# A change to a kernel

A Trainium2 kernel in raw Bass. Each change is traced through the code before it is run; then its result is given, and at the end why.

## The inputs

The reference program's inputs, by name, type and shape:

~~~text
x: float32 [12500, 32]
src: int32 [200000]
dst: int32 [200000]
edge_attr_3: float32 [200000, 3]
edge_attr_5: float32 [200000, 5]
edge_type_86: int32 [200000]
edge_weight1: float32 [200000, 1]
L0_gnn_W: float32 [6, 8, 8]
L1_gnn_weight: float32 [16, 32, 32]
L1_gnn_w_comp: float32 [86, 16]
L1_gnn_self_loop_weight: float32 [32, 32]
L1_gnn_A1_w: float32 [32, 32]
L1_gnn_A1_b: float32 [32]
L1_gnn_A2_w: float32 [32, 32]
L1_gnn_A2_b: float32 [32]
L1_gnn_rel_emb: float32 [86, 32]
~~~

## The kernel

This version passes the check below. Parts that the changes do not touch are left out, as marked.

~~~python
import concourse.bass as bass
from concourse import mybir
from contextlib import ExitStack
import numpy as np
F32 = mybir.dt.float32
I32 = mybir.dt.int32
I16 = mybir.dt.int16
U8 = mybir.dt.uint8
BF16 = mybir.dt.bfloat16
F32R = mybir.dt.float32r
ALU = mybir.AluOpType
ACT = mybir.ActivationFunctionType
AX_X = mybir.AxisListType.X
N, F = 12500, 32
E = 200000
NREL, NBASE = 86, 16
P = 128
M = -(-N // P)
NPAD = M * P
NWIN = NPAD + P
J = 12
GE = P * J
FULL = E // GE
JT = -(-(E - FULL * GE) // P)
NG = FULL + 1
T = FULL * J + JT
EPAD = T * P
WN = 16
JH = J // 2
HW = JH * WN
NCH = 7
MC = M // NCH
NP = [2, 2]
NPM = max(NP)
NS = FULL * NPM
PS = NS // (2 * NPM)
ROUND = 1.5 * 2 ** 23
HALF = 12
MQ = P // F
MU = 3 * MQ
NU = -(-M // MU)
KA = F + 1
KT = KA + NBASE
C0, C1 = 9, 17
PASSES = -(-N // WN)
QS = [[0, 3, 5, 7, 9], [0, 5, 9, 13, 17]]
CQ = [3, 5]
NOWHERE = NWIN + 1
EPS = 1e-5
SUMS0, CENTRED0, SUMS1 = (slice(a * F, (a + 1) * F) for a in range(3))
OUT = [slice(0, 2 * F), SUMS1]
assert NOWHERE < 1 << 15 and NREL <= 1 << 8
assert NCH * MC == M and FULL % 2 == 0 and JT <= JH and PS <= P
def gathers_of_pass(n, q):
    return len(range(q, FULL, 4)) * (J - NP[n]) + (JT if q == FULL % 4 else 0)
class Group:
    def __init__(self, i, r, k):
        self.i, self.r, self.k = i, r, k
        self.b = r % 2
        self.q = r % 4
        self.s = i * 4 + r
        self.tail = isinstance(self.s, int) and self.s == FULL
        self.nj = JT if self.tail else J
    def order(self):
        return self.k * NG + self.s + 1
    def order2(self):
        return self.k * len(range(self.b, NG, 2)) + self.i * 2 + self.r // 2 + 1
    def order4(self):
        return self.k * len(range(self.q, NG, 4)) + self.i + self.r // 4 + 1
    def halves(self):
        return -(-self.nj // JH), min(self.nj, JH) * WN
    def full_order(self):
        return self.k * FULL + self.s + 1
    def full_order2(self):
        return self.k * len(range(self.b, FULL, 2)) + self.i * 2 + self.r // 2 + 1
    def gathers(self, n):
        if self.tail:
            return gathers_of_pass(n, self.q)
        return (self.i + self.r // 4 + 1) * (J - NP[n])
    def gathered_tiles(self, n):
        return self.nj if self.tail else J - NP[n]
    def found_tiles(self, n):
        if self.tail:
            return []
        return [(i, J - NP[n] + i, (self.b * NP[n] + i) % 2, (self.full_order() - 1) * NP[n] + i + 1) for i in range(NP[n])]
def unit(u):
    return slice(u * MU, min((u + 1) * MU, M))
def wait(eng, sem, n):
    if not isinstance(n, int) or n > 0:
        eng.wait_ge(sem, n)
def over_steps(eng, k, body, lag):
    def step(i, r):
        body([Group(i, r - d, k) if not isinstance(i, int) or 0 <= i * 4 + r - d < NG else None for d in range(lag + 1)])
    for t in range(4):
        step(0, t)
    with eng.Fori(0, FULL // 4 - 1) as i:
        for u in range(4):
            step(i, 4 + u)
    for t in range(FULL // 4 * 4, NG + lag):
        step(0, t)
def all_steps(body, lag):
    for s in range(NG + lag):
        body([Group(0, s - d, 0) if 0 <= s - d < NG else None for d in range(lag + 1)])
def build(nc, x, src_t, dst_t, dnext_t, dst, etype, edge, tile_first, tile_last, group_first, group_last, group_of_tile,
          place_first, ramp, cg, w0, w1, a1b, a2, a2b, relT, wcomp, out):
    q_short = nc.dram_tensor("q_short", (NS * P,), I16).ap()
    h_table = [nc.dram_tensor(f"h_table{n}", (NPAD, F), F32).ap() for n in range(2)]
    dst_short = nc.dram_tensor("dst_short", (EPAD,), I16).ap()
    typ_short = nc.dram_tensor("typ_short", (EPAD,), U8).ap()
    p_table = nc.dram_tensor("p_table", (NWIN, 3 * KA), BF16).ap()
    with ExitStack() as ctx:
        def sb(name, shape, dt=F32):
            return ctx.enter_context(nc.sbuf_tensor(name, shape, dt))
        def sem(name):
            return ctx.enter_context(nc.semaphore(name))
        ps = ctx.enter_context(nc.psum_tensor("ps", [P, 8, 512], F32))
        G_ps = ps[:, 0:2, :]
        ex_ps = ps[:, 2:4, :]
        oT_ps = ps[0:2 * F, 4, :]
        o_ps = ps[0:HW, 4, 2 * HW:2 * HW + 4 * F].rearrange("p (h o) -> p h o", h=2)
        win_ps = ps[0:3 * F, 4, 2 * HW + 4 * F:2 * HW + 4 * F + P]
        found_ps = [ps[:, 5 + b, 0:MC * F].rearrange("p (f m) -> p f m", f=F) for b in range(2)]
        S_ps = ps[:, 7, 0:J * WN].rearrange("p (j n) -> p j n", j=J)
        iota_ps = ps[:, 7, J * WN:J * WN + P]
        block_ps = ps[:, 7, J * WN + P:J * WN + P + NCH]
        q_ps = ps[0:PS, 0:2, :].rearrange("p b n -> p (b n)")[:, 0:2 * NPM * P]
        agg_ps = [ps[:, b, 0:MC * F].rearrange("p (m f) -> p m f", f=F) for b in range(2)]
        hT_ps = [ps[:, 2 + b, 0:MU // MQ * P] for b in range(2)]
        p_ps = [ps[:, 4 + b, 0:MU * KA] for b in range(2)]
        ramp_sb = sb("ramp_sb", [P, P + 2])
        iota_row, iota_col, node_in_tile = ramp_sb[:, 0:P], ramp_sb[:, P:P + 1], ramp_sb[0:HW, P + 1:P + 2]
        ident = sb("ident", [P, P])
        zero = sb("zero", [P, 3 * KA], BF16)
# ... lines 134 to 148 left out
        X = sb("X", [P, M, F])
        H = sb("H", [P, M, F])
        squares = sb("squares", [P, 2, MC, F])
        row_sum = sb("row_sum", [P, M])
        row_var = sb("row_var", [P, M])
# ... lines 154 to 168 left out
        idx = sb("idx", [P, T], I32)
        h_2 = sb("h_2", [P, 2, NCH, F, MC], F32R)
        blocks = sb("blocks", [P, 2, NCH, P], F32R)
        node_all = sb("node_all", [P, NG])
        coef0 = sb("coef0", [P, 2, J, C0])
        dst_b = sb("dst_b", [P, 2, GE], I16)
        typ_b = sb("typ_b", [NREL, 2, GE], U8)
        p_win = sb("p_win", [P, 2, 3, KA], BF16)
        xg = sb("xg", [P, 4, J, F])
        dots = sb("dots", [P, J])
        score = sb("score", [P, J])
# ... lines 180 to 182 left out
        Z = sb("Z", [P, 2, J, C1 * WN])
# ... lines 184 to 189 left out
        spare = scratch[:, 5 * NG + T // 2 + 2:5 * NG + T]
        picked = spare[:, 0:MC * F].bitcast(F32).rearrange("p (f m) -> p f m", f=F)
        spare2 = scratch[:, 5 * NG + T + T // 4 + 2:5 * NG + 2 * T]
        place_in_block = spare2[:, 0:NS].bitcast(F32)
        q_b = spare2[:, NS:NS + NPM * P].bitcast(I16).rearrange("p (b i e) -> p b i e", b=2, i=NPM)
        flat = squares[:].rearrange("p b m f -> p (b m f)")
        R = flat[0:HW, 0:4 * P].rearrange("p (b h n) -> p b h n", b=2, h=2)
# ... lines 197 to 204 left out
        dstT, typT = (flat[:, at + i * J * P // 2:at + (i + 1) * J * P // 2].bitcast(BF16)[0:n].rearrange("p (j e) -> p j e", e=P)
                      for i, n in ((0, P), (1, NREL)))
        q_rows = coef1[:].rearrange("p b j c -> p (b j c)").bitcast(I16)[0:PS, 0:2 * NPM * P]
        span = squares[0:1].rearrange("p b m f -> p (b m f)")[:, 0:NG]
        words = p_left[:].rearrange("p m k -> p (m k)").bitcast(I32)
# ... lines 210 to 236 left out
        class Edge:
            def __init__(self, n):
# ... lines 239 to 241 left out
                self.gathered = [sem(f"gathered{n}_{q}") for q in range(4)]
                self.q_in = [sem(f"q_in{n}_{b}") for b in range(2)]
                self.block_set = sem(f"block_set{n}")
                self.found = sem(f"found{n}")
                self.taken = sem(f"taken{n}")
                self.picked = sem(f"picked{n}")
                self.gather_go = sem(f"gather_go{n}")
                self.load_go = sem(f"load_go{n}")
# ... lines 250 to 264 left out
                self.R_set = sem(f"R_set{n}")
                self.summed = sem(f"summed{n}")
                self.G_set = sem(f"G_set{n}")
                self.projected = sem(f"projected{n}")
# ... lines 269 to 278 left out
        def all_passes(eng, passes, restart=None, finish=None):
            passes(0)
            eng.wait_ge(beyond_set, 1)
            too_far = eng.value_load(beyond[0:1, 0:1], min_val=0, max_val=1)
            with eng.If(too_far):
                if restart:
                    restart()
                with eng.Fori(1, PASSES + 1) as k:
                    passes(k)
                if finish:
                    finish()
        @block.sync
        def _(sp):
            for c in range(NCH):
                sp.dma_start(X[:, c * MC:(c + 1) * MC, :],
                             x.rearrange("(p m) f -> p m f", m=M)[:, c * MC:(c + 1) * MC, :]).then_inc(x_in[c], 16)
            sp.dma_start(idx[:], src_t).then_inc(idx_in, 16)
            sp.dma_start(ramp_sb[:], ramp).then_inc(consts_in, 16)
# ... lines 297 to 310 left out
            def store_h(n, c):
                table = h_table[n].rearrange("(p m) f -> p m f", m=M)
                sp.wait_ge(h_set, n * NCH + c + 1)
                sp.dma_start(table[:, c * MC:(c + 1) * MC, :], h_rows[n][:, c * MC:(c + 1) * MC, :])\
                  .then_inc(h_stored[n], 16)
            def store_p(u):
                table = p_table[0:NPAD, :].rearrange("(p m) k -> p m k", m=M)
                sp.wait_ge(p_set, u + 1)
                sp.dma_start(table[:, unit(u), :], p_rows[:, unit(u)].rearrange("p m a k -> p m (a k)")).then_inc(p_stored, 16)
            def edge_loads(n):
                L = layers[n]
                def tiles(g):
                    return slice(FULL * J, T) if g.tail else bass.ds(g.s * J, J)
                def pass_started(g):
                    if isinstance(g.s, int) and g.s < 2 and not isinstance(g.k, int):
                        sp.wait_ge(L.added, g.k * NG)
                        sp.nop().then_inc(L.load_go, 1)
                        sp.wait_ge(L.moved_on, g.k * (2 + n))
                        sp.nop().then_inc(L.load_go, 1)
                def load_coefs(g):
                    wait(sp, L.Z_set, g.order() * 2 - 4)
                    sp.nop().then_inc(L.load_go, 1)
                    sp.dma_start(coef0[:, g.b, 0:g.nj, :], edge[:, tiles(g), :]).then_inc(L.coef_in[g.b], 16)
                def load_q(g):
                    wait(sp, L.block_set, (g.full_order() - 2) * NP[n])
                    sp.nop().then_inc(L.load_go, 1)
                    sp.dma_start(q_b[:, g.b], q_short[bass.ds(g.s * NPM * P, NPM * P)].rearrange("(i e) -> i e", e=P)
                                 .partition_broadcast(P)).then_inc(L.q_in[g.b], 16)
                def load_rows(g):
                    b, ne = g.b, g.nj * P
                    edges = slice(FULL * GE, EPAD) if g.tail else bass.ds(g.s * GE, GE)
                    wait(sp, L.typT_set, g.order() - 2)
                    sp.nop().then_inc(L.load_go, 1)
                    sp.dma_start(dst_b[:, b, 0:ne], dst_short[edges].partition_broadcast(P)).then_inc(L.rows_in[b], 16)
                    sp.dma_start(typ_b[:, b, 0:ne], typ_short[edges].partition_broadcast(NREL)).then_inc(L.rows_in[b], 16)
                def load_pwin(g):
                    base = sp.value_load(bases[0:1, n, bass.ds(g.s, 1)], min_val=0, max_val=NPAD)
                    wait(sp, L.ex_done, g.order() - 2)
                    sp.nop().then_inc(L.load_go, 1)
                    sp.dma_start(p_win[:, g.b].rearrange("p a k -> p (a k)"), p_table[bass.ds(base, P), :])\
                      .then_inc(L.pwin_in[g.b], 16)
                def early(g, groups):
                    return isinstance(g.s, int) and isinstance(g.k, int) and g.s < groups
                def loads(g):
                    pass_started(g)
                    if not g.tail:
                        load_q(g)
                    if n == 0:
                        load_coefs(g)
                    else:
                        if not early(g, 2):
                            load_rows(g)
                        load_pwin(g)
# ... lines 364 to 387 left out
            for c in range(NCH):
                lo, hi = c * MC, (c + 1) * MC
                sp.wait_ge(out_set, c + 1)
                sp.dma_start(rows[0:112, lo:hi, :], X[0:112, lo:hi, :]).then_inc(out_done, 16)
# ... lines 392 to 398 left out
        def _(pool):
            def edge_gathers(n):
                L = layers[n]
                def gather(g):
                    wait(pool, L.summed, g.order() - 4)
                    pool.nop().then_inc(L.gather_go, 1)
                    for t in range(g.s * J, g.s * J + g.gathered_tiles(n)):
                        pool.indirect_dma_start(
                            xg[:, g.q, t - g.s * J, :], None, h_table[n],
                            bass.IndirectOffsetOnAxis(ap=idx[:, t:t + 1], axis=0)).then_inc(L.gathered[g.q], 16)
                def one_pass(k):
                    if not isinstance(k, int):
                        pool.wait_ge(L.added, k * NG)
                        pool.nop().then_inc(L.gather_go, 1)
                        pool.inc_swdge_sem(L.gathered, [16 * gathers_of_pass(n, q) for q in range(4)], mode="sub")
                        pool.nop().then_inc(L.recounted, 1)
                    for s in range(NG):
                        gather(Group(0, s, k))
# ... lines 417 to 423 left out
        def _(pe):
            def turn_agg(rows, c, used, count, done):
                wait(pe, used, count)
                for m in range(MC):
                    at = c * MC + m
                    last = pe.transpose(agg_ps[c % 2][:, m, :], aggT[rows, at:at + M * (P - 1) + 1:M], ident[rows, rows])
                last.then_inc(done, 1)
            def node_tables(u):
                if u < NU:
                    pe.wait_ge(h_set, NCH + -(-unit(u).stop // MC))
                    wait(pe, hT_set, u - 1)
                    for m in range(0, unit(u).stop - u * MU, MQ):
# ... lines 436 to 447 left out
            def edge_sums(n):
                L = layers[n]
                qs, cq = QS[n], CQ[n]
                no = OUT[n].stop - OUT[n].start
                weights = w0c if n == 0 else w1_sb
                def find_rows(g):
                    for i, j, b, o in g.found_tiles(n):
                        pe.wait_ge(L.block_set, o)
                        wait(pe, L.taken, o - 2)
                        for c in range(NCH):
                            for a in range(2):
                                last = pe.matmul(found_ps[b], blocks[:, b, c, :], h_2[:, a, c],
                                                 start=(c == 0 and a == 0), stop=(c == NCH - 1 and a == 1))
                        last.then_inc(L.found, 1)
                def attention_rows(g):
                    pe.wait_ge(L.dstT_set, g.order())
                    pe.wait_ge(L.typT_set, g.order())
                    pe.wait_ge(L.pwin_in[g.b], g.order2() * 16)
                    wait(pe, L.coef_set, g.order() - 1)
                    for j in range(g.nj):
                        to = ex_ps[:, j // JH, j % JH * KT:j % JH * KT + KT]
                        for a in range(3):
                            pe.matmul(to, typT[:, j, :], rel_3[:, a, :], start=(a == 0), stop=False)
                        for a in range(3):
                            last = pe.matmul(to[:, 0:KA], dstT[:, j, :], p_win[:, g.b, a, :], start=False, stop=(a == 2))
                    last.then_inc(L.ex_done, 1)
                def project(g):
                    hh, w = g.halves()
                    pe.wait_ge(L.G_set, g.order())
                    wait(pe, L.oT_set, g.order() - 1)
                    wait(pe, L.added, g.order() - 1)
                    for c in range(cq):
                        rows = P if c < cq - 1 else F
                        last = pe.matmul(oT_ps[0:no, 0:hh * w], weights[0:rows, c, :], G_sb[0:rows, c, 0:hh, 0:w],
                                         start=(c == 0), stop=(c == cq - 1))
                    last.then_inc(L.projected, 1)
                def turn(g):
                    hh, w = g.halves()
                    pe.wait_ge(L.oT_set, g.order())
                    wait(pe, L.o_set, g.order() - 1)
                    pe.nop().then_inc(L.turn_go, 1)
                    for h in range(hh):
                        last = pe.transpose(o_ps[0:w, h, 0:no], oT_sb[0:no, h, 0:w], ident[0:no, 0:no])
                    last.then_inc(L.turned, 1)
                def place_rows(g):
                    hh, w = g.halves()
                    pe.wait_ge(L.o_set, g.order())
                    pe.wait_ge(L.R_set, g.order())
                    wait(pe, L.added, g.order() - 1)
                    pe.nop().then_inc(L.turn_go, 1)
                    for h in range(hh):
                        last = pe.matmul(win_ps[OUT[n]], o_sb[0:w, h, 0:no], R[0:w, g.b, h, :], start=(h == 0),
                                         stop=(h == hh - 1), tile_position=(0, OUT[n].start))
                    last.then_inc(L.placed, 1)
                def sum_edges(g, back):
                    wait(pe, L.G_set, g.order() - 1)
                    pe.wait_ge(L.gathered[g.q], g.gathers(n) * 16)
                    if not g.tail:
                        pe.wait_ge(L.picked, g.full_order() * NP[n])
                    pe.wait_ge(L.Z_set, g.order() * 2 - 1)
                    for j in range(g.nj):
# ... lines 509 to 511 left out
                        for q in range(4):
                            last = pe.matmul(bank[q * F:(q + 1) * F, 0:qs[q + 1] - qs[q], j % JH, :], xg[:, g.q, j, :],
                                             Z[:, g.b, j, qs[q] * WN:qs[q + 1] * WN], start=True, stop=True,
                                             tile_position=(0, q * F))
                        if j == g.nj - 1:
                            last.then_inc(L.summed, 1)
                        if back and j == min(g.nj, J // 3) - 1:
                            turn(back)
                        if back and j == min(g.nj, 2 * J // 3) - 1:
                            place_rows(back)
                def step(gs):
                    if gs[0]:
                        find_rows(gs[0])
                    if n == 1 and gs[0]:
                        attention_rows(gs[0])
                    if gs[2]:
                        project(gs[2])
                    if gs[1]:
                        sum_edges(gs[1], gs[2])
                    elif gs[2]:
                        turn(gs[2])
                        place_rows(gs[2])
                def one_pass(k):
                    if not isinstance(k, int):
                        pe.wait_ge(L.recounted, k)
                        over_steps(pe, k, step, 2)
                    else:
                        all_steps(step, 2)
                all_passes(pe, one_pass)
# ... lines 541 to 546 left out
            pe.wait_ge(q_of_set, 3)
            for c in range(2 * NPM):
                last = pe.transpose(q_ps[:, c * P:(c + 1) * P], q_of[:, c * PS:(c + 1) * PS], ident[:])
            last.then_inc(q_turned, 1)
# ... lines 551 to 573 left out
        def _(act):
            def node_rows(n, c):
                if c < NCH:
                    act.wait_ge(agg_used if n else centred_set, c + 1)
                    if c >= 2:
                        act.wait_ge(var_set, n * NCH + c - 1)
                    act.activation(squares[:, c % 2], H[:, c * MC:(c + 1) * MC, :], ACT.Square).then_inc(squares_set, 1)
                if c >= 1:
                    act.wait_ge(var_set, n * NCH + c)
                    act.activation(row_std[:, (c - 1) * MC:c * MC], row_var[:, (c - 1) * MC:c * MC], ACT.Sqrt,
                                   bias=eps[:, 0:1], scale=1.0 / F).then_inc(std_set, 1)
            def node_tables(u):
                if u < NU:
                    act.wait_ge(h_turned, u + 1)
                    wait(act, p_mm, u - 1)
                    k, n = min(MQ, M - u * MU) * F, -(-(unit(u).stop - u * MU) // MQ) * P
                    act.activation(hT[0:k, u % 2, 0:n], hT_ps[u % 2][0:k, 0:n], ACT.Copy).then_inc(hT_set, 1)
                if u >= 1:
                    v = u - 1
                    act.wait_ge(p_mm, v + 1)
                    rows = p_ps[v % 2][:, 0:(unit(v).stop - v * MU) * KA].rearrange("p (m k) -> p m k", k=KA)
                    act.activation(p_left[:, unit(v), :], rows, ACT.Copy).then_inc(p_full_set, 1)
                    act.activation(p_rows[:, unit(v), 0, :], rows, ACT.Copy).then_inc(p_high_set, 1)
            def split_rows(n):
                for c in range(NCH):
                    act.wait_ge(cut_set, n * NCH + c + 1)
                    act.activation(h_2[:, 0, c].rearrange("p f m -> p m f"), squares[:, c % 2], ACT.Copy).then_inc(high_set, 1)
            def edge_copies(n):
                L = layers[n]
                cq = CQ[n]
                no = OUT[n].stop - OUT[n].start
                def attention(g):
                    act.wait_ge(L.score_set, g.order())
                    act.activation(score_r[:, 0:g.nj], score[:, 0:g.nj], ACT.Relu).then_inc(L.score_r_set, 1)
                    act.wait_ge(L.score_r_set, g.order())
                    act.activation(att[:, 0:g.nj], score_r[:, 0:g.nj], ACT.Tanh, scale=float(F) ** -0.5)\
                       .then_inc(L.att_set, 1)
                def one_hots(g):
# ... lines 612 to 614 left out
                    dst_1h, typ_1h = (v[:, 0:nj, :].rearrange("p j e -> p (j e)") for v in (dstT, typT))
                    node = node_all[:, FULL:NG] if g.tail else node_all[:, bass.ds(g.s, 1)]
                    act.activation(dst_1h, dst_b[:, b, 0:nj * P], ACT.Abs, bias=node, scale=-1.0).then_inc(L.dst_off_set, 1)
                    act.activation(typ_1h, typ_b[:, b, 0:nj * P], ACT.Abs, bias=iota_col[0:NREL], scale=-1.0)\
# ... lines 619 to 623 left out
                def copy_G(g):
                    hh, w = g.halves()
                    act.wait_ge(L.summed, g.order())
                    wait(act, L.projected, g.order() - 1)
                    bank = G_ps[:, 0:hh, 0:cq * HW].rearrange("p h (c w) -> p h c w", c=cq)
                    to = G_sb[:, 0:cq, 0:hh, 0:w].rearrange("p c h w -> p h c w")
                    act.activation(to[0:F, :, cq - 1, :], bank[0:F, :, cq - 1, 0:w], ACT.Copy)
                    act.activation(to[:, :, 0:cq - 1, :], bank[:, :, 0:cq - 1, 0:w], ACT.Copy).then_inc(L.G_set, 1)
                def copy_oT(g):
                    hh, w = g.halves()
                    act.wait_ge(L.projected, g.order())
                    wait(act, L.turned, g.order() - 1)
                    act.activation(oT_sb[0:no, 0:hh, 0:w], oT_ps[0:no, 0:hh * w].rearrange("p (h w) -> p h w", h=hh),
                                   ACT.Copy).then_inc(L.oT_set, 1)
                def copy_o(g):
                    hh, w = g.halves()
                    act.wait_ge(L.turned, g.order())
                    wait(act, L.placed, g.order() - 1)
                    act.activation(o_sb[0:w, 0:hh, 0:no], o_ps[0:w, 0:hh, 0:no], ACT.Copy).then_inc(L.o_set, 1)
                def step(gs):
                    if n == 1 and gs[0]:
                        one_hots(gs[0])
                    if n == 1 and gs[1]:
                        attention(gs[1])
                    if gs[2]:
                        copy_G(gs[2])
                        copy_oT(gs[2])
                        copy_o(gs[2])
                def one_pass(k):
                    if n == 1 and not isinstance(k, int):
                        act.wait_ge(L.moved_on, k * (2 + n))
                    over_steps(act, k, step, 2)
                all_passes(act, one_pass)
            act.wait_ge(eps_set, 1)
            act.activation(row_std[:, 0:1], eps[:], ACT.Sqrt)
            for c in range(NCH + 1):
                node_rows(0, c)
            act.wait_ge(q_turned, 1)
            act.activation(q_rows, q_ps, ACT.Copy).then_inc(q_rows_set, 1)
            act.wait_ge(pw_ps_ready, 1)
            act.wait_ge(p_w4_zero, 1)
            for q in range(MQ):
                at = slice(q * F, (q + 1) * F)
                act.activation(p_w4[at, q * KA:(q + 1) * KA], ps[at, 6, 0:KA], ACT.Copy).then_inc(pw_set, 1)
            act.activation(rel_tab[:, 0:KA], ps[0:NREL, 7, 0:KA], ACT.Copy).then_inc(pw_set, 1)
            split_rows(0)
            act.wait_ge(h_stored[0], 16 * NCH)
            act.wait_ge(split_set, NCH)
            act.dma_start(dst_words, dst.rearrange("(p t) -> p t", t=T)).then_inc(words_in, 16)
            act.dma_start(typ_words, etype.rearrange("(p t) -> p t", t=T)).then_inc(words_in, 16)
            act.wait_ge(short_set, 2)
            act.dma_start(dst_short.rearrange("(p t) -> p t", t=T), dst_16).then_inc(short_stored, 16)
            act.dma_start(typ_short.rearrange("(p t) -> p t", t=T), typ_8).then_inc(short_stored, 16)
            edge_copies(0)
            for c in range(NCH + 1):
                node_rows(1, c)
            for u in range(NU + 1):
                node_tables(u)
            split_rows(1)
            act.wait_ge(p_set, NU)
            edge_copies(1)
        @block.vector
        def _(dve):
            def node_rows(n):
                for c in range(NCH + 2):
                    new, mid, old = (slice(a * MC, (a + 1) * MC) for a in (c, c - 1, c - 2))
                    o = n * NCH + c + 1
                    if n == 1 and c < NCH:
                        dve.wait_ge(centred_turned, c + 1)
                        dve.tensor_tensor(H[:, new, :], H[:, new, :], agg_ps[c % 2], ALU.add).then_inc(agg_used, 1)
                    if 1 <= c <= NCH:
                        dve.wait_ge(squares_set, o - 1)
                        dve.tensor_reduce(row_var[:, mid], squares[:, (c - 1) % 2], AX_X, ALU.add).then_inc(var_set, 1)
                    if n == 0 and c < NCH:
                        dve.wait_ge(x_in[c], 16)
                        dve.tensor_reduce(row_sum[:, new], X[:, new, :], AX_X, ALU.add).then_inc(sum_set, 1)
                    if c >= 2:
                        dve.wait_ge(std_set, o - 2)
                        dve.reciprocal(row_rstd[:, old], row_std[:, old]).then_inc(rstd_set, 1)
                    if n == 0 and c < NCH:
                        dve.wait_ge(sum_set, o)
                        dve.scalar_tensor_tensor(out=H[:, new, :], in0=row_sum[:, new].unsqueeze(2).broadcast_to([P, MC, F]),
                                                 scalar=-1.0 / F, in1=X[:, new, :], op0=ALU.mult, op1=ALU.add)\
                           .then_inc(centred_set, 1)
                    if c >= 2:
                        dve.wait_ge(rstd_set, o - 2)
                        dve.wait_ge(squares_set, o - 2)
                        dve.scalar_tensor_tensor(out=h_rows[n][:, old, :], in0=H[:, old, :], scalar=0.0,
                                                 in1=row_rstd[:, old].unsqueeze(2).broadcast_to([P, MC, F]),
                                                 op0=ALU.max, op1=ALU.mult).then_inc(h_set, 1)
            def split_rows(n):
                for c in range(NCH):
                    o = n * NCH + c + 1
                    rows = h_rows[n][:, c * MC:(c + 1) * MC, :]
                    wait(dve, high_set, o - 2)
                    wait(dve, split_set, o - 2)
                    dve.tensor_scalar(squares[:, c % 2].bitcast(I32), rows.bitcast(I32), -1 << HALF, None, ALU.bitwise_and)\
                       .then_inc(cut_set, 1)
                    dve.wait_ge(cut_set, o)
                    dve.tensor_tensor(h_2[:, 1, c].rearrange("p f m -> p m f"), rows, squares[:, c % 2], ALU.subtract)\
                       .then_inc(split_set, 1)
            def split_p(c):
                at = unit(c)
                dve.wait_ge(p_high_set, c + 1)
                dve.tensor_tensor(p_left[:, at, :], p_left[:, at, :], p_rows[:, at, 0, :], ALU.subtract).then_inc(p_left_set, 1)
                dve.wait_ge(p_left_set, c + 1)
                dve.tensor_copy(p_rows[:, at, 1, :], p_left[:, at, :]).then_inc(p_mid_set, 1)
                dve.wait_ge(p_mid_set, c + 1)
                dve.tensor_tensor(p_rows[:, at, 2, :], p_left[:, at, :], p_rows[:, at, 1, :], ALU.subtract).then_inc(p_set, 1)
            def edge_work(n):
                L = layers[n]
                C = C0 if n == 0 else C1
                def tiles(v, g):
                    return v[:, FULL * J:T] if g.tail else v[:, bass.ds(g.s * J, J)]
                def block_rows(g):
                    for i, j, b, o in g.found_tiles(n):
                        dve.wait_ge(L.q_in[g.b], g.full_order2() * 16)
                        wait(dve, L.found, o - 2)
                        dve.tensor_tensor(blocks[:, b], q_b[:, g.b, NPM - NP[n] + i, :].unsqueeze(1).broadcast_to([P, NCH, P]),
                                          block_ps.unsqueeze(2).broadcast_to([P, NCH, P]), ALU.is_equal).then_inc(L.block_set, 1)
                def pick_rows(g):
                    for i, j, b, o in g.found_tiles(n):
                        u = g.s * NPM + NPM - NP[n] + i
                        dve.wait_ge(L.found, o)
                        wait(dve, L.picked, o - 1)
                        dve.scalar_tensor_tensor(out=picked, in0=iota_row[:, 0:MC].unsqueeze(1).broadcast_to([P, F, MC]),
                                                 scalar=place_in_block[:, bass.ds(u, 1)], in1=found_ps[b],
                                                 op0=ALU.is_equal, op1=ALU.mult).then_inc(L.taken, 1)
                        dve.wait_ge(L.taken, o)
                        wait(dve, L.summed, g.order() - 4)
                        dve.tensor_reduce(xg[:, g.q, j, :], picked, AX_X, ALU.add).then_inc(L.picked, 1)
                def nodes(g):
                    nj = g.nj
                    wait(dve, L.Z_set, g.order() * 2 - 2)
                    dve.tensor_tensor(S_ps[:, 0:nj, :], tiles(rel_all, g).unsqueeze(2).broadcast_to([P, nj, WN]),
                                      iota_ps[:, 0:WN].unsqueeze(1).broadcast_to([P, nj, WN]), ALU.is_equal)\
                       .then_inc(L.S_set, 1)
                def last_edges(g):
                    b, nj = g.b, g.nj
                    wait(dve, L.Z_set, g.order() * 2 - 4)
                    one = iota_ps[:, 1:2]
                    dve.tensor_tensor(coef1[:, b, 0:nj, NBASE], tiles(last_all, g), one.broadcast_to([P, nj]), ALU.mult)\
                       .then_inc(L.last_set, 1)
                def banks(v, nj):
                    return v.rearrange("p (h j) f -> p h j f", j=min(nj, JH))
                def ex_rows(nj):
                    return ex_ps[:, 0:-(-nj // JH), 0:min(nj, JH) * KT].rearrange("p h (j k) -> p h j k", k=KT)
                def scores(g):
                    nj, o = g.nj, g.order()
                    rows = ex_rows(nj)
                    dve.wait_ge(L.gathered[g.q], g.gathers(n) * 16)
                    if not g.tail:
                        dve.wait_ge(L.picked, g.full_order() * NP[n])
                    dve.wait_ge(L.ex_done, o)
                    dve.tensor_tensor(banks(prod[:, 0:nj, :], nj), banks(xg[:, g.q, 0:nj, :], nj), rows[:, :, :, 0:F],
                                      ALU.mult).then_inc(L.prod_set, 1)
                    dve.wait_ge(L.prod_set, o)
                    dve.tensor_reduce(dots[:, 0:nj], prod[:, 0:nj, :], AX_X, ALU.add).then_inc(L.dots_set, 1)
                    dve.wait_ge(L.dots_set, o)
                    two, jj = "p (h j) -> p h j", min(nj, JH)
                    dve.tensor_tensor(score[:, 0:nj].rearrange(two, j=jj), dots[:, 0:nj].rearrange(two, j=jj),
                                      rows[:, :, :, F], ALU.add).then_inc(L.score_set, 1)
                def coefficients(g):
                    nj = g.nj
                    dve.wait_ge(L.att_set, g.order())
                    dve.tensor_tensor(banks(coef1[:, g.b, 0:nj, 0:NBASE], nj), ex_rows(nj)[:, :, :, KA:KT],
                                      banks(att[:, 0:nj].unsqueeze(2).broadcast_to([P, nj, NBASE]), nj),
                                      ALU.mult).then_inc(L.coef_set, 1)
                def spread(g):
                    b, nj, o = g.b, g.nj, g.order()
                    if n == 0:
                        dve.wait_ge(L.coef_in[b], g.order2() * 16)
                        coef = coef0[:, b, 0:nj, :]
                    else:
                        dve.wait_ge(L.coef_set, o)
                        dve.wait_ge(L.last_set, o)
                        coef = coef1[:, b, 0:nj, :]
                    dve.wait_ge(L.S_set, o)
                    wait(dve, L.summed, o - 2)
                    for lo in range(0, nj, JH):
                        js, k = slice(lo, min(lo + JH, nj)), min(JH, nj - lo)
                        dve.tensor_tensor(Z[:, b, js, 0:C * WN].rearrange("p j (c n) -> p j c n", n=WN),
                                          coef[:, js, :].unsqueeze(3).broadcast_to([P, k, C, WN]),
                                          S_ps[:, js, :].unsqueeze(2).broadcast_to([P, k, C, WN]),
                                          ALU.mult).then_inc(L.Z_set, 2 if g.tail else 1)
                    hh, w = g.halves()
                    wait(dve, L.placed, o - 2)
                    at = place[0:w, FULL, 0:hh] if g.tail else place[0:w, bass.ds(g.s, 1), :].rearrange("p a h -> p (a h)")
                    dve.tensor_tensor(R[0:w, b, 0:hh, :], at.unsqueeze(2).broadcast_to([w, hh, P]),
                                      iota_ps[0:w].unsqueeze(1).broadcast_to([w, hh, P]), ALU.is_equal)\
                       .then_inc(L.R_set, 1)
                def add(g):
                    base = dve.value_load(bases[0:1, n, bass.ds(g.s, 1)], min_val=0, max_val=NPAD)
                    dve.wait_ge(L.placed, g.order())
                    wait(dve, L.added, g.order() - 1)
                    window = aggT[OUT[n], bass.ds(base, P)]
                    dve.tensor_tensor(window, window, win_ps[OUT[n]], ALU.add).then_inc(L.added, 1)
                def step(gs):
                    if gs[3]:
                        add(gs[3])
                    if gs[0]:
                        block_rows(gs[0])
                    if gs[1]:
                        pick_rows(gs[1])
                    if n == 1 and gs[1]:
                        scores(gs[1])
                    if n == 1 and gs[0]:
                        last_edges(gs[0])
                    if gs[1]:
                        nodes(gs[1])
                    if n == 1 and gs[1]:
                        coefficients(gs[1])
                    if gs[1]:
                        spread(gs[1])
                def restart():
                    dve.wait_ge(L.added, NG)
                    dve.memset(aggT[OUT[n], :], 0.0).then_inc(L.restarted, 1)
                    dve.tensor_scalar(rel_all[:], rel_group[:], float(WN), None, ALU.add).then_inc(L.restarted, 1)
                    if n == 1:
                        dve.tensor_scalar(node_all[:], node_all[:], float(-WN), None, ALU.add).then_inc(L.restarted, 1)
                    dve.tensor_scalar(bases[:, n, :], bases[:, n, :], float(-WN), None, ALU.add).then_inc(L.restarted, 1)
                    dve.tensor_copy(place[:].rearrange("p g h -> p (g h)"), node_in_tile.broadcast_to([HW, NG * 2]))\
                       .then_inc(L.restarted, 1)
                    dve.wait_ge(L.restarted, 4 + n)
                def one_pass(k):
                    if not isinstance(k, int):
                        dve.wait_ge(L.added, k * NG)
                        dve.tensor_scalar(rel_all[:], rel_all[:], float(-WN), None, ALU.add).then_inc(L.moved_on, 1)
                        if n == 1:
                            dve.tensor_scalar(node_all[:], node_all[:], float(WN), None, ALU.add).then_inc(L.moved_on, 1)
                        dve.tensor_scalar(bases[:, n, :], bases[:, n, :], float(WN), float(NPAD), ALU.add, ALU.min)\
                           .then_inc(L.moved_on, 1)
                        dve.wait_ge(L.moved_on, k * (2 + n))
                        dve.wait_ge(L.recounted, k)
                    over_steps(dve, k, step, 3)
                dve.wait_ge(agg_cleared, 1)
                all_passes(dve, one_pass, restart, lambda: dve.wait_ge(L.added, (PASSES + 1) * NG))
                dve.wait_ge(L.added, NG)
                dve.nop().then_inc(sums_done, 1)
            dve.memset(zero[:], 0.0).then_inc(pad_zero, 1)
            dve.memset(eps[:], EPS).then_inc(eps_set, 1)
            dve.memset(p_w4[:], 0.0).then_inc(p_w4_zero, 1)
            node_rows(0)
            dve.wait_ge(consts_in, 16)
            dve.wait_ge(windows_in, 16 * 12)
            dve.tensor_tensor(ident[:], iota_row, iota_col.broadcast_to([P, P]), ALU.is_equal).then_inc(ident_set, 1)
            dve.wait_ge(idx_in, 16)
            found_idx = idx[:, 0:FULL * J].rearrange("p (g j) -> p g j", j=J)[:, :, J - NPM:J]
            q_2d = q_of.rearrange("p (g i) -> p g i", i=NPM)
            place_2d = place_in_block.rearrange("p (g i) -> p g i", i=NPM)
            dve.tensor_scalar(q_2d, found_idx, 1.0 / MC, -(MC - 1) / (2.0 * MC), ALU.mult, ALU.add).then_inc(q_of_set, 1)
            dve.wait_ge(q_of_set, 1)
            dve.tensor_scalar(q_2d, q_2d, ROUND, None, ALU.add).then_inc(q_of_set, 1)
            dve.wait_ge(q_of_set, 2)
            dve.tensor_scalar(q_2d, q_2d, -ROUND, None, ALU.add).then_inc(q_of_set, 1)
            dve.wait_ge(q_of_set, 3)
            dve.tensor_tensor(rel_all[:], dst_all, first_all, ALU.subtract).then_inc(windows_set, 1)
            dve.tensor_tensor(rel_group[:], dst_all, group_all, ALU.subtract).then_inc(windows_set, 1)
            dve.tensor_tensor(last_all[:], dst_all, dnext_all, ALU.not_equal).then_inc(windows_set, 1)
            dve.tensor_tensor(node_all[:], base_all, iota_col.broadcast_to([P, NG]), ALU.add).then_inc(windows_set, 1)
            dve.tensor_copy(iota_ps, iota_row).then_inc(windows_set, 1)
            dve.tensor_tensor(place[:], place_all, base_all[0:HW].unsqueeze(2).broadcast_to([HW, NG, 2]), ALU.subtract)\
               .then_inc(place_set, 1)
            dve.wait_ge(place_set, 1)
            dve.tensor_scalar(place[:], place[:], node_in_tile, None, ALU.add).then_inc(windows_set, 1)
            dve.tensor_tensor(tile_row[1].bitcast(F32), tile_row[1], tile_row[0], ALU.subtract).then_inc(span_set, 1)
            dve.tensor_tensor(span, group_row[1], group_row[0], ALU.subtract).then_inc(span_set, 1)
            dve.wait_ge(span_set, 2)
            dve.tensor_reduce(span_max[:, 0:1], tile_row[1].bitcast(F32), AX_X, ALU.max).then_inc(span_max_set, 1)
            dve.tensor_reduce(span_max[:, 1:2], span, AX_X, ALU.max).then_inc(span_max_set, 1)
            dve.wait_ge(span_max_set, 2)
            dve.tensor_scalar(too_wide[:, 0:1], span_max[:, 0:1], float(WN), None, ALU.is_ge).then_inc(wide_set, 1)
            dve.tensor_scalar(too_wide[:, 1:2], span_max[:, 1:2], float(P), None, ALU.is_ge).then_inc(wide_set, 1)
            dve.wait_ge(wide_set, 2)
            dve.tensor_tensor(beyond[:], too_wide[:, 0:1], too_wide[:, 1:2], ALU.max).then_inc(beyond_set, 1)
            dve.scalar_tensor_tensor(out=place_2d, in0=q_2d, scalar=float(-MC), in1=found_idx, op0=ALU.mult, op1=ALU.add)\
               .then_inc(windows_set, 1)
            dve.scalar_tensor_tensor(out=block_ps, in0=iota_col.broadcast_to([P, NCH]), scalar=float(NCH), in1=iota_row[:, 0:NCH],
                                     op0=ALU.mult, op1=ALU.add).then_inc(windows_set, 1)
            dve.wait_ge(weights_in, 128)
            dve.tensor_tensor(w0c[:, :, 0:F], w0_sb[:], cg_sb[:], ALU.mult).then_inc(w0_set, 1)
            dve.wait_ge(w0_set, 1)
            dve.tensor_reduce(w0_sum[:], w0c[:, :, 0:F], AX_X, ALU.add).then_inc(w0_set, 1)
            dve.wait_ge(w0_set, 2)
            dve.scalar_tensor_tensor(out=w0c[:, :, F:2 * F], in0=w0_sum[:].unsqueeze(2).broadcast_to([P, CQ[0], F]),
                                     scalar=-1.0 / F, in1=w0c[:, :, 0:F], op0=ALU.mult, op1=ALU.add).then_inc(w0_set, 1)
            dve.tensor_scalar(relb_sb[:], relT_sb[:], a2b_sb[:, 0:1], None, ALU.add).then_inc(relb_set, 1)
            dve.wait_ge(pw_set, 1 + MQ)
            dve.tensor_copy(rel_3[:, 0, :], rel_tab[:]).then_inc(rel_3_set, 1)
            dve.wait_ge(rel_3_set, 1)
            dve.tensor_tensor(rel_left[:], rel_tab[:], rel_3[:, 0, :], ALU.subtract).then_inc(rel_left_set, 1)
            dve.wait_ge(rel_left_set, 1)
            dve.tensor_copy(rel_3[:, 1, :], rel_left[:]).then_inc(rel_3_set, 1)
            dve.wait_ge(rel_3_set, 2)
            dve.tensor_tensor(rel_3[:, 2, :], rel_left[:], rel_3[:, 1, :], ALU.subtract).then_inc(rel_3_set, 1)
            dve.wait_ge(q_turned, 1)
            split_rows(0)
            dve.wait_ge(words_in, 32)
            dve.tensor_copy(dst_16, dst_words).then_inc(short_set, 1)
            dve.tensor_copy(typ_8, typ_words).then_inc(short_set, 1)
            dve.wait_ge(windows_set, 8)
            edge_work(0)
            dve.wait_ge(h_stored[0], 16 * NCH)
            node_rows(1)
# ... lines 928 to 930 left out
            for c in range(NCH):
                dve.wait_ge(agg_turned, c + 1)
                xc = X[:, c * MC:(c + 1) * MC, :]
                dve.tensor_tensor(xc, xc, agg_ps[c % 2], ALU.add).then_inc(x_set, 1)
            edge_work(1)
            for c in range(NCH):
                dve.wait_ge(agg_turned, NCH + c + 1)
                xc = X[:, c * MC:(c + 1) * MC, :]
                dve.scalar_tensor_tensor(out=xc, in0=agg_ps[c % 2], scalar=0.0, in1=xc,
                                         op0=ALU.max, op1=ALU.add).then_inc(out_set, 1)
def _cg_table():
    import math
    combos = [(0, 0, 0), (0, 1, 1), (1, 0, 1), (1, 1, 0), (1, 1, 1), (2, 1, 1)]
    def coeff(j1, m1, j2, m2, j3, m3):
        if m3 != m1 + m2:
            return 0.0
        f = math.factorial
        vmin = max(0, j2 - j3 - m1, j1 + m2 - j3)
        vmax = min(j1 + j2 - j3, j1 - m1, j2 + m2)
        pref = (2 * j3 + 1) * f(j3 + j1 - j2) * f(j3 - j1 + j2) * f(j1 + j2 - j3) / f(j1 + j2 + j3 + 1)
# ... lines 951 to 956 left out
    def su2(l1, l2, l3):
        c = np.zeros((2 * l1 + 1, 2 * l2 + 1, 2 * l3 + 1), dtype=np.complex128)
        for m1 in range(-l1, l1 + 1):
            for m2 in range(-l2, l2 + 1):
                if -l3 <= m1 + m2 <= l3:
                    c[m1 + l1, m2 + l2, m1 + m2 + l3] = coeff(l1, m1, l2, m2, l3, m1 + m2)
        return c
    def real(l):
        q = np.zeros((2 * l + 1, 2 * l + 1), dtype=np.complex128)
        for m in range(-l, 0):
            q[l + m, l + abs(m)] = 1 / np.sqrt(2)
            q[l + m, l - abs(m)] = -1j / np.sqrt(2)
        q[l, l] = 1.0
        for m in range(1, l + 1):
            q[l + m, l + abs(m)] = (-1) ** m / np.sqrt(2)
            q[l + m, l - abs(m)] = 1j * (-1) ** m / np.sqrt(2)
        return (-1j) ** l * q
# ... lines 974 to 986 left out
def _quarters(w, layer):
    w = np.asarray(w)
    to = np.zeros((4, F, CQ[layer], F), w.dtype)
    for q in range(4):
        lo, hi = QS[layer][q:q + 2]
        to[q, :, 0:hi - lo] = w[lo:hi].transpose(1, 0, 2)
    return to.reshape(P, CQ[layer], F)
def kernel(x, src, dst, edge_attr_3, edge_attr_5, edge_type_86, edge_weight1, L0_gnn_W, L1_gnn_weight, L1_gnn_w_comp,
# ... lines 995 to 997 left out
    def pad(a, n, value=0):
        a = np.asarray(a)
        return np.concatenate([a, np.full((n - a.shape[0],) + a.shape[1:], value, a.dtype)])
    def turned(a):
        return a.reshape((T, P) + a.shape[1:]).swapaxes(0, 1)
# ... lines 1003 to 1011 left out
    arrays = {
# ... lines 1013 to 1026 left out
        "ramp": np.concatenate([np.tile(steps.T, (P, 1)), steps, steps % WN], axis=1),
# ... lines 1028 to 1038 left out
    args = [nc.dram_tensor(k, v.shape, mybir.dt.from_np(v.dtype), kind="ExternalInput").ap() for k, v in arrays.items()]
    args.append(nc.dram_tensor("out_0_dram", (N, F), F32, kind="ExternalOutput").ap())
# ... lines 1041 to 1044 left out
~~~

## The check

Each version is built for the chip and then run in the instruction-level simulator with its race detector on. The run must end, and the outputs must be finite and agree with the reference within bounds. A version can fail by a data race, a semaphore race, a deadlock, NaN or inf, wrong values, a read of memory that it has not written, or a refusal by the build. The simulator fills memory that was never written with NaN and refuses most reads of bytes that still belong to an earlier tile.

## Change 1, to the kernel above

~~~diff
--- before.py
+++ after.py
@@ -30,7 +30,7 @@
 HW = JH * WN
 NCH = 7
 MC = M // NCH
-NP = [2, 2]
+NP = [3, 2]
 NPM = max(NP)
 NS = FULL * NPM
 PS = NS // (2 * NPM)
@@ -735,23 +735,33 @@
                 C = C0 if n == 0 else C1
                 def tiles(v, g):
                     return v[:, FULL * J:T] if g.tail else v[:, bass.ds(g.s * J, J)]
-                def block_rows(g):
-                    for i, j, b, o in g.found_tiles(n):
-                        dve.wait_ge(L.q_in[g.b], g.full_order2() * 16)
-                        wait(dve, L.found, o - 2)
-                        dve.tensor_tensor(blocks[:, b], q_b[:, g.b, NPM - NP[n] + i, :].unsqueeze(1).broadcast_to([P, NCH, P]),
-                                          block_ps.unsqueeze(2).broadcast_to([P, NCH, P]), ALU.is_equal).then_inc(L.block_set, 1)
-                def pick_rows(g):
-                    for i, j, b, o in g.found_tiles(n):
-                        u = g.s * NPM + NPM - NP[n] + i
-                        dve.wait_ge(L.found, o)
-                        wait(dve, L.picked, o - 1)
-                        dve.scalar_tensor_tensor(out=picked, in0=iota_row[:, 0:MC].unsqueeze(1).broadcast_to([P, F, MC]),
-                                                 scalar=place_in_block[:, bass.ds(u, 1)], in1=found_ps[b],
-                                                 op0=ALU.is_equal, op1=ALU.mult).then_inc(L.taken, 1)
-                        dve.wait_ge(L.taken, o)
-                        wait(dve, L.summed, g.order() - 4)
-                        dve.tensor_reduce(xg[:, g.q, j, :], picked, AX_X, ALU.add).then_inc(L.picked, 1)
+                def block_rows(g, tile):
+                    i, j, b, o = tile
+                    dve.wait_ge(L.q_in[g.b], g.full_order2() * 16)
+                    wait(dve, L.found, o - 2)
+                    dve.tensor_tensor(blocks[:, b], q_b[:, g.b, NPM - NP[n] + i, :].unsqueeze(1).broadcast_to([P, NCH, P]),
+                                      block_ps.unsqueeze(2).broadcast_to([P, NCH, P]), ALU.is_equal).then_inc(L.block_set, 1)
+                def pick_rows(g, tile):
+                    i, j, b, o = tile
+                    u = g.s * NPM + NPM - NP[n] + i
+                    dve.wait_ge(L.found, o)
+                    wait(dve, L.picked, o - 1)
+                    dve.scalar_tensor_tensor(out=picked, in0=iota_row[:, 0:MC].unsqueeze(1).broadcast_to([P, F, MC]),
+                                             scalar=place_in_block[:, bass.ds(u, 1)], in1=found_ps[b],
+                                             op0=ALU.is_equal, op1=ALU.mult).then_inc(L.taken, 1)
+                    dve.wait_ge(L.taken, o)
+                    wait(dve, L.summed, g.order() - 4)
+                    dve.tensor_reduce(xg[:, g.q, j, :], picked, AX_X, ALU.add).then_inc(L.picked, 1)
+                def found_rows(new, old):
+                    old_tiles = old.found_tiles(n) if old else []
+                    new_tiles = new.found_tiles(n) if new else []
+                    for i in range(max(len(old_tiles), len(new_tiles))):
+                        if new_tiles:
+                            block_rows(new, new_tiles[i])
+                        if i < 2 and old_tiles:
+                            pick_rows(old, old_tiles[i - 2 if NP[n] > 1 else 0])
+                        if i >= 2 and new_tiles:
+                            pick_rows(new, new_tiles[i - 2])
                 def nodes(g):
                     nj = g.nj
                     wait(dve, L.Z_set, g.order() * 2 - 2)
@@ -821,10 +831,7 @@
                 def step(gs):
                     if gs[3]:
                         add(gs[3])
-                    if gs[0]:
-                        block_rows(gs[0])
-                    if gs[1]:
-                        pick_rows(gs[1])
+                    found_rows(gs[0], gs[1])
                     if n == 1 and gs[1]:
                         scores(gs[1])
                     if n == 1 and gs[0]:
~~~

### Trace

1. The hunks in order.
 - Hunk 1 sets `NP = [3, 2]`. It touches `NPM`, `NS`, `PS`, `q_short`, `q_ps`, `q_rows`, `place_in_block`, `q_b`, `found_tiles`, `gathered_tiles` and `gathers_of_pass`.
 - Hunk 2 makes `block_rows` and `pick_rows` work on one tile, and adds `found_rows(new, old)`, which interleaves them. It touches `blocks`, `found_ps` (banks 5 and 6), `picked`, `xg`, and the semaphores `block_set`, `found`, `taken` and `picked`.
 - Hunk 3 calls `found_rows(gs[0], gs[1])` in the vector step.

2. Constants.
 - M = 98, MC = 14, FULL = 130, JT = 3, NG = 131, T = 1563.
 - NPM goes from 2 to 3 and NS from 260 to 390. PS = 390 // 6 = 65, unchanged, and 65 * 6 = 390 exactly.
 - The assertion `PS <= P` holds.

3. Does the larger index table still fit its aliases?
 - `spare2` runs from 655 + 1563 + 390 + 2 = 2610 to 655 + 3126 = 3781, which is 1171 words.
 - `place_in_block` takes words 0..389. `q_b` takes `NS:NS + NPM * P` = 390..773, which is 768 int16 = 2 * 3 * 128. Both fit, and they are disjoint.
 - `picked` needs 448 of the 780 words of `spare`.
 - `q_rows` needs 768 int16 of `coef1`. Columns up to index `NBASE` give 17 per tile, so 2 * 12 * 17 = 408 elements. The old slice took 512 int16, so the elements must be wider than 16 bits; at four bytes they give 816, and 768 fits.
 - The definitions of `q_of`, `scratch` and `coef1`, and the store to `q_short`, are left out and are not guessed at.

4. `q_ps` now takes 768 of 1024 columns.
 - Transposes c = 0..3 fill bank 0, and c = 4, 5 land at 512..767 in bank 1. No single transpose crosses a bank.
 - The `q_rows` copy reads both banks in one ScalarE instruction. The Trainium skill's advanced-details page says trn2 may read several PSUM banks with one instruction.
 - Can `G_ps` overwrite bank 1 too soon? ScalarE issues the q copy before the copies that raise `pw_set`. VectorE waits `pw_set, 1 + MQ` before `edge_work(0)`, and TensorE waits `Z_set` before writing `G_ps`. ScalarE is a strict FIFO, and the same chain guards bank 0.

5. Indices of the found tiles.
 - For layer 0, o = 3s + i + 1 and b = (3 * (s % 2) + i) % 2. For s = 0: b = 0,1,0. For s = 1: o = 4,5,6 and b = 1,0,1. For s = 129: o = 388..390 and b = 1,0,1. So b = (o - 1) % 2 throughout. A later pass adds k * 390, which is even.
 - Layer 0 uses j = 9, 10, 11 and u = 3s + i. Layer 1 uses j = 10, 11 and u = 3s + 1 + i. `found_idx` takes columns `J-NPM:J` = 9..11, so u = 3s + 1 is column 10. Both layers match.
 - The top u is 389, inside 390. `q_short[bass.ds(g.s * NPM * P, NPM * P)]` ends at 129 * 384 + 384 = 49920 = NS * P.

6. Gathers.
 - `gathered_tiles(0)` is 9, so indirect DMAs fill j = 0..8 and VectorE fills 9..11, disjoint.
 - For s = 4i + r, `(self.i + self.r // 4 + 1) * 9` counts the earlier groups of that q plus this one. For s = 7 (i = 0, r = 7) that is 18.
 - The tail has q = 2. Groups 2, 6, ..., 126 number 32, so 32 * 9 + 3 = 291, and `gathers_of_pass(0, 2)` gives the same.

7. The loop in `found_rows`, layer 0.
 - Step 0: block o=1, block o=2, block o=3 (waits found 1), pick o=1.
 - Step 1: block o=4 (found 2), pick `old_tiles[-2]` o=2, block o=5 (found 3), pick `old_tiles[-1]` o=3, block o=6 (found 4), pick new o=4.
 - Step 64: block 193, pick 191, block 194, pick 192, block 195, pick 193.
 - Step 129: block 388, pick 386, block 389, pick 387, block 390, pick 388.
 - Step 130, new is the tail with no tiles: pick 389 and pick 390, and nothing at i = 2. Step 131 has the tail as old and does nothing.
 - Each tile is built once and picked once, in order of o.

8. Does the pick of a new tile inside its own step close a cycle?
 - VectorE in step s waits found 3s+1, which TensorE raises at the start of its step s, after `block_set` 3s+1 and `taken` 3s-1. Both come earlier in VectorE's step s.
 - TensorE must first finish step s-1. `find_rows(s-1)` ends on taken 3s-2, picked at VectorE step s-1, i = 2.
 - `project(s-3)` and `place_rows(s-3)` need `added` s-3, whose last addition is `add(s-4)` in VectorE step s-1. `R_set` of s-3 comes from step s-2.
 - `sum_edges(s-2)` needs picked 3(s-1), reached at step s-1, i = 1, and `Z_set` of s-2 from `spread` in step s-1. Lines 509 to 511 inside it are left out; both halves of Z are written in that same step.
 - ScalarE's `copy_G(s-3)` needs summed s-2, from TensorE step s-2. No link returns to a later part of VectorE's step s.

9. Does the third tile of `find_rows` stall?
 - TensorE for 3s+3 waits `block_set` 3s+3, built at i = 2 after found 3s+1, and `taken` 3s+1, the new pick that follows. That pick needs only found 3s+1, already raised.
 - Without this early pick the third tile would stay unfound until the next step, which explains the split.

10. The index loads. `load_q(s)` waits `block_set` (s-1)*3, so every block of group s-2 is built before its `q_b[b]` is overwritten. VectorE waits `full_order2() * 16` on the per-parity `q_in`, and each DMA there adds 16. SP reaches `load_q(s)` after `load_coefs(s-1)`, which needs Z of s-3, from VectorE step s-2.

11. Races on the moved pick.
 - The new pick writes `xg[:, g.q, 9, :]`. `wait(dve, L.summed, g.order() - 4)` asks for s-3 sums, so group s-4, the last user of the slot, has been read.
 - `picked` is rewritten only after `L.picked` o-1 and reduced only after `L.taken` o.
 - `found_ps[b]` is rewritten only after `taken` o-2, and `blocks[:, b]` only after `found` o-2. With alternating b, TensorE never writes the bank VectorE reads.
 - An early count of 3s+1 in `picked` cannot mislead `sum_edges`, which waits a multiple of 3.

12. Layer 1 has two tiles. Step s gives block 2s+1, pick 2s-1, block 2s+2, pick 2s. The block waits found 2s-1 and the pick needs the same value, so nothing new is held up. The branch i >= 2 is never reached, and `scores` still follows both picks.

13. Operands. `block_rows` and `pick_rows` keep their operands, with at most one PSUM tensor input each. Values for tile 9 now come from the two-part `h_2` sum, the method already used for tiles 10 and 11, so precision is of the same kind.

14. Forecast: no printed line gives a fault. The riskiest access is the early pick into `xg[:, g.q, 9, :]` in the group's own step, closed by `wait(dve, L.summed, g.order() - 4)` and by the TensorE chain of step 8. The remaining risk lies in the omitted placement of `q_of` and the omitted store to `q_short`. The version is expected to pass.

Verdict before the run: it passes the check (chance of passing: 86 in 100).

### Result

The version passed the check. It also gave the right result on a Trainium2 chip.

## Why change 1 passed

A near version deadlocked:

~~~text
DeadlockException: Deadlock detected!
simulate(): machine quiescent with 38 timeline(s) still parked — deadlock:
  core 0 I-113: parked on SemWait { wait: SyncWait { sync_type: semaphore, id: 196, ant_name: Some("Z_set0"), wait_mode: sem_ge_imm, wait_value: Some(2), wait_reg: None }, receive_overhead_ns: 0 }
  core 0 I-1484: parked on SemWait { wait: SyncWait { sync_type: semaphore, id: 198, ant_name: Some("summed0"), wait_mode: sem_ge_imm, wait_value: Some(1), wait_reg: None }, receive_overhead_ns: 8 }
[cut]
~~~

From that version to this one:

~~~diff
--- before.py
+++ after.py
@@ -736,21 +736,31 @@
                 def tiles(v, g):
                     return v[:, FULL * J:T] if g.tail else v[:, bass.ds(g.s * J, J)]
-                def block_rows(g):
-                    for i, j, b, o in g.found_tiles(n):
-                        dve.wait_ge(L.q_in[g.b], g.full_order2() * 16)
-                        wait(dve, L.found, o - 2)
-                        dve.tensor_tensor(blocks[:, b], q_b[:, g.b, NPM - NP[n] + i, :].unsqueeze(1).broadcast_to([P, NCH, P]),
-                                          block_ps.unsqueeze(2).broadcast_to([P, NCH, P]), ALU.is_equal).then_inc(L.block_set, 1)
-                def pick_rows(g):
-                    for i, j, b, o in g.found_tiles(n):
-                        u = g.s * NPM + NPM - NP[n] + i
-                        dve.wait_ge(L.found, o)
-                        wait(dve, L.picked, o - 1)
-                        dve.scalar_tensor_tensor(out=picked, in0=iota_row[:, 0:MC].unsqueeze(1).broadcast_to([P, F, MC]),
-                                                 scalar=place_in_block[:, bass.ds(u, 1)], in1=found_ps[b],
-                                                 op0=ALU.is_equal, op1=ALU.mult).then_inc(L.taken, 1)
-                        dve.wait_ge(L.taken, o)
-                        wait(dve, L.summed, g.order() - 4)
-                        dve.tensor_reduce(xg[:, g.q, j, :], picked, AX_X, ALU.add).then_inc(L.picked, 1)
+                def block_rows(g, tile):
+                    i, j, b, o = tile
+                    dve.wait_ge(L.q_in[g.b], g.full_order2() * 16)
+                    wait(dve, L.found, o - 2)
+                    dve.tensor_tensor(blocks[:, b], q_b[:, g.b, NPM - NP[n] + i, :].unsqueeze(1).broadcast_to([P, NCH, P]),
+                                      block_ps.unsqueeze(2).broadcast_to([P, NCH, P]), ALU.is_equal).then_inc(L.block_set, 1)
+                def pick_rows(g, tile):
+                    i, j, b, o = tile
+                    u = g.s * NPM + NPM - NP[n] + i
+                    dve.wait_ge(L.found, o)
+                    wait(dve, L.picked, o - 1)
+                    dve.scalar_tensor_tensor(out=picked, in0=iota_row[:, 0:MC].unsqueeze(1).broadcast_to([P, F, MC]),
+                                             scalar=place_in_block[:, bass.ds(u, 1)], in1=found_ps[b],
+                                             op0=ALU.is_equal, op1=ALU.mult).then_inc(L.taken, 1)
+                    dve.wait_ge(L.taken, o)
+                    wait(dve, L.summed, g.order() - 4)
+                    dve.tensor_reduce(xg[:, g.q, j, :], picked, AX_X, ALU.add).then_inc(L.picked, 1)
+                def found_rows(new, old):
+                    old_tiles = old.found_tiles(n) if old else []
+                    new_tiles = new.found_tiles(n) if new else []
+                    for i in range(max(len(old_tiles), len(new_tiles))):
+                        if new_tiles:
+                            block_rows(new, new_tiles[i])
+                        if i < 2 and old_tiles:
+                            pick_rows(old, old_tiles[i - 2 if NP[n] > 1 else 0])
+                        if i >= 2 and new_tiles:
+                            pick_rows(new, new_tiles[i - 2])
                 def nodes(g):
                     nj = g.nj
@@ -822,8 +832,5 @@
                     if gs[3]:
                         add(gs[3])
-                    if gs[0]:
-                        block_rows(gs[0])
-                    if gs[1]:
-                        pick_rows(gs[1])
+                    found_rows(gs[0], gs[1])
                     if n == 1 and gs[1]:
                         scores(gs[1])
~~~

The risk is the order of blocks and picks once a group has three found tiles over two buffers. VectorE's `wait(dve, L.found, o - 2)` before block o and TensorE's `wait(pe, L.taken, o - 2)` before find o let blocks run only so far ahead of picks.

The near version called all of `block_rows(gs[0])` before `pick_rows(gs[1])`. In step 1, block o=5 waits found 3. Find o=3 waits taken 1. Taken 1 comes from the pick of o=1, queued on VectorE behind block o=5. Neither engine can move.

No `spread` has run by then, so `Z_set0` and `summed0` stay at 0. That fits the message: I-113 asks `Z_set0` for 2, likely the `load_coefs` of group 2, and I-1484 asks `summed0` for 1, likely a wait for the first group's sum. The printed part does not show the found/taken pair; the code gives it.

Here `pick_rows(new, new_tiles[i - 2])` picks o=1 in step 0, so found 3 can be raised before block o=5 waits for it. Afterwards `old_tiles[i - 2 if NP[n] > 1 else 0]` picks the remaining two between the blocks. The rule is in the code: before block o waits found o-2, pick o-4 must already be issued. With two tiles per group the old order met it, since in step s the last block, 2s+2, needs only pick 2s-2, issued in step s-1.

The trace in hindsight. The forecast was right. Steps 7 and 8 decided it: the order by hand, then TensorE's chain, both of which hold on a recount.

Step 9 has the right mechanism but two false phrases. "would stay unfound until the next step": with the old order find o=3 never runs, because step 1 parks at block o=5 ahead of pick o=1. "needs only found 3s+1": `pick_rows` also waits picked 3s and summed s-3, both met without a cycle, the latter noted in step 11.

Step 3 left `q_of`, `scratch`, `coef1` and the `q_short` store open, and step 8 left open lines inside `sum_edges`. The pass settles these for the checker, and the chip's right result supports them there.

To carry over. When the number of items per group exceeds the buffers shared by a producer and a consumer, list for each block the pick that its wait depends on through the other engine, and check that this pick is issued earlier on the same in-order queue, from the second group on.
